# A change to a kernel

A Trainium2 kernel in Tile. Each change is traced through the code before it is run; then its result is given, and at the end why.

## The inputs

From the reference program:

~~~python
kernel_name = 'mk_conv_attn_hybrid_d4_conv_nhwc128_c1eae9'
~~~

The reference program's inputs, by name, type and shape:

~~~text
x: float32 [2, 64, 64, 128]
L0_conv_W_in: float32 [512, 128]
L0_conv_conv_w: float32 [256, 1, 3, 3]
L0_conv_conv_b: float32 [256]
L0_conv_x_proj_w: float32 [4, 40, 256]
L0_conv_dt_proj_w: float32 [4, 256, 8]
L0_conv_dt_proj_b: float32 [4, 256]
L0_conv_A_logs: float32 [1024, 16]
L0_conv_Ds: float32 [1024]
L0_conv_ln_w: float32 [256]
L0_conv_ln_b: float32 [256]
L0_conv_W_out: float32 [128, 256]
L1_conv_kernel: float32 [3, 3, 128, 128]
L1_conv_bias: float32 [128]
L1_conv_offset_w: float32 [3, 3, 128, 18]
L1_conv_offset_b: float32 [18]
L2_attn_W_in: float32 [128, 512]
L2_attn_W_delta: float32 [256, 256]
L2_attn_W_B: float32 [256, 256]
L2_attn_W_C: float32 [256, 256]
L2_attn_W_out: float32 [256, 128]
L2_attn_A: float32 [256, 256]
L2_attn_D: float32 [256]
L2_ffn_sigma: float32 [16]
L2_ffn_phi: float32 [4096, 16]
L2_ffn_M_u: float32 [4, 3, 128, 128]
L2_ffn_M_phi_plus: float32 [4, 16, 128, 128]
L2_ffn_M_phi_minus: float32 [4, 16, 128, 128]
L2_ffn_log_weights: float32 [4]
L2_ffn_gumbel: float32 [4]
L3_attn_Wq: float32 [128, 128]
L3_attn_bq: float32 [128]
L3_attn_Wk: float32 [128, 128]
L3_attn_bk: float32 [128]
L3_attn_Wv: float32 [128, 128]
L3_attn_bv: float32 [128]
L3_ffn_gate_w: float32 [64, 128]
L3_ffn_gate_b: float32 [64]
L3_ffn_weight1: float32 [64, 129, 512]
L3_ffn_weight2: float32 [64, 513, 128]
~~~

## The kernel

This version passes the check below. Parts that the changes do not touch are left out, as marked.

~~~python
from contextlib import ExitStack
import numpy as np
import concourse.bass as bass
import concourse.tile as tile
from concourse import mybir
from concourse.masks import make_identity
F32 = mybir.dt.float32
I32 = mybir.dt.int32
BF16 = mybir.dt.bfloat16
AF = mybir.ActivationFunctionType
ALU = mybir.AluOpType
AX = mybir.AxisListType
PSUM = bass.MemoryType.PSUM
DRAM = bass.MemoryType.DRAM
P = 128
B, HH, WW, C = 2, 64, 64, 128
L = HH * WW
NT = B * L // P
NTB = L // P
N = 512
PV = dict(conv_w=(0, 18), conv_b=(18, 2), dt_b=(20, 8), a_log=(28, 128), ds=(156, 8), ln_w=(164, 2), ln_b=(166, 2), bq=(168, 1), gate_b=(169, 1))
NPV = 170
RV = dict(offset_b=(0, 18), bias1=(18, 128), bkv=(146, 256), log_w=(402, 4), gumbel=(406, 4), sigma=(410, 16))
NRV = 426
PAD = 512
NPHI = PAD + L // 2
TS = 67
class Ctx:
    def __init__(self, tc, ins, pool):
        self.tc, self.nc, self.ins = tc, tc.nc, ins
        nc = tc.nc
        self.ident = pool.tile([P, P], F32, name="ident")
        make_identity(nc, self.ident)
        self.pv = pool.tile([P, NPV], F32, name="pv")
        nc.sync.dma_start(out=self.pv, in_=ins["pv"])
        self.rv = pool.tile([P, NRV], F32, name="rv")
        nc.sync.dma_start(out=self.rv, in_=ins["rv"][0].partition_broadcast(P))
        self.ones = pool.tile([1, P], F32, name="ones")
        nc.vector.memset(self.ones, 1.0)
        self.turn = 0
    def v(self, name):
        at, n = PV[name]
        return self.pv[:, at : at + n]
    def r(self, name):
        at, n = RV[name]
        return self.rv[:, at : at + n]
    def copy(self, out, in_):
        self.turn ^= 1
        if self.turn:
            self.nc.vector.tensor_copy(out, in_)
        else:
            self.nc.scalar.copy(out, in_)
def rsqrt(nc, pool, out, var, eps, shape, tag):
    v = pool.tile(shape, F32, name=f"{tag}_v", tag=f"{tag}_v")
    s = pool.tile(shape, F32, name=f"{tag}_s", tag=f"{tag}_s")
    nc.vector.tensor_scalar(v, var, eps, None, ALU.add)
    nc.scalar.activation(s, v, AF.Sqrt)
    nc.vector.reciprocal(out, s)
    nc.vector.tensor_tensor(s, out, out, ALU.mult)
    nc.vector.tensor_tensor(s, s, v, ALU.mult)
    nc.vector.tensor_scalar(s, s, -0.5, 1.5, ALU.mult, ALU.add)
    nc.vector.tensor_tensor(out, out, s, ALU.mult)
def to_channels(k, ps, out, tile_of, n):
    for g in range(0, n, 4):
        pt = ps.tile([P, N], F32, name="pt", tag="ps")
        for j in range(4):
            k.nc.tensor.transpose(pt[:, j * P : (j + 1) * P], tile_of(g + j), k.ident)
        k.copy(out[:, g * P : (g + 4) * P], pt)
def layernorm(k, pool, ps, t0, n, tag, xn=None, xt=None):
    nc = k.nc
    st = pool.tile([P, n, 6], F32, name=f"{tag}_st", tag=f"{tag}_st")
    mv = pool.tile([P, n, 2], F32, name=f"{tag}_mv", tag=f"{tag}_mv")
    rs = pool.tile([P, n], F32, name=f"{tag}_rs", tag=f"{tag}_rs")
# ... lines 74 to 77 left out
    def normalised(i):
        if xn is not None:
            o = xn[:, i, :]
        else:
            o = pool.tile([P, C], F32, name=f"{tag}_n", tag=f"{tag}_n", bufs=6)
        nc.vector.tensor_scalar(o, k.X[:, t0 + i, :], mv[:, i, 0:1], rs[:, i : i + 1], ALU.subtract, ALU.mult)
        return o
# ... lines 85 to 89 left out
def groupnorm(k, pool, ps, gmat, xt, tag):
    nc = k.nc
    st = pool.tile([P, 8, 6], F32, name=f"{tag}_st", tag=f"{tag}_st")
    mv = pool.tile([P, 2], F32, name=f"{tag}_mv", tag=f"{tag}_mv")
# ... lines 94 to 96 left out
    mg = pool.tile([P, 1], F32, name=f"{tag}_mg", tag=f"{tag}_mg")
    pm = ps.tile([P, N], F32, name="pm", tag="ps")
    nc.tensor.matmul(pm[:, 0:1], gmat, mv[:, 0:1], start=True, stop=True)
    nc.vector.tensor_copy(mg, pm[:, 0:1])
    q = pool.tile([P, 1], F32, name=f"{tag}_q", tag=f"{tag}_q")
# ... lines 102 to 104 left out
    pq = ps.tile([P, N], F32, name="pq", tag="ps")
    nc.tensor.matmul(pq[:, 0:1], gmat, q, start=True, stop=True)
    rs = pool.tile([P, 1], F32, name=f"{tag}_rs", tag=f"{tag}_rs")
    rsqrt(nc, pool, rs, pq[:, 0:1], 1e-5, [P, 1], tag)
    nc.vector.tensor_scalar(xt, xt, mg, rs, ALU.subtract, ALU.mult)
def zero_frame(nc, t):
    nc.gpsimd.memset(t[:, 0, :], 0.0)
    nc.gpsimd.memset(t[:, 65, :], 0.0)
    nc.gpsimd.memset(t[:, 1:65, 0:1], 0.0)
    nc.gpsimd.memset(t[:, 1:65, 65:66], 0.0)
def layer0(k):
    tc, nc, ins, X = k.tc, k.nc, k.ins, k.X
    T = N
    NC = L // T
    with ExitStack() as es:
        enter = es.enter_context
        cst = enter(tc.tile_pool(name="l0c", bufs=1))
        big = enter(tc.tile_pool(name="l0b", bufs=1))
        dr = enter(tc.tile_pool(name="l0d", bufs=1, space=DRAM))
        w_xp = cst.tile([P, 2, 4, P], F32, name="w_xp")
        nc.sync.dma_start(out=w_xp, in_=ins["xp0"].rearrange("(a p) k c -> p a k c", p=P))
        w_dt = cst.tile([P, 4, 256], F32, name="w_dt")
        nc.sync.dma_start(out=w_dt[96:104], in_=ins["dtw0"])
        sel = cst.tile([80, 16, P], BF16, name="sel")
# ... lines 129 to 131 left out
        w_out = cst.tile([P, 2, C], F32, name="w_out")
        nc.sync.dma_start(out=w_out, in_=ins["w_out0"].rearrange("(a p) c -> p a c", p=P))
        w_ow = cst.tile([P, 2, C], F32, name="w_ow")
        w_ob = cst.tile([P, 2, C], F32, name="w_ob")
# ... lines 136 to 138 left out
        mean_w = cst.tile([P, P], F32, name="mean_w")
        nc.vector.memset(mean_w, 1.0 / 256)
        an = cst.tile([P, 8, 16], F32, name="an")
        nc.scalar.activation(an.rearrange("p a n -> p (a n)"), k.v("a_log"), AF.Exp)
        nc.vector.tensor_scalar(an, an, -1.0, None, ALU.mult)
        dd = cst.tile([P, 8, P], F32, name="dd")
        for i in range(8):
            nc.vector.tensor_scalar(dd[:, i, :], k.ident, k.v("ds")[:, i : i + 1], None, ALU.mult)
        U = big.tile([P, 2, L], F32, name="U")
        zs = dr.tile([2, P, B * L], F32, name="zs")
        for b in range(B):
            Xb = X[:, b * NTB : (b + 1) * NTB, :]
            with ExitStack() as e2:
                pre = e2.enter_context(tc.tile_pool(name=f"l0p{b}", bufs=1))
                wk = e2.enter_context(tc.tile_pool(name=f"l0w{b}", bufs=3))
                ps = e2.enter_context(tc.tile_pool(name=f"l0ps{b}", bufs=6, space=PSUM))
                gmat = pre.tile([P, P], F32, name="gmat")
                nc.sync.dma_start(out=gmat, in_=ins["gmat"])
                w_in = pre.tile([P, 512], F32, name="w_in")
                nc.sync.dma_start(out=w_in, in_=ins["w_in0"])
                xt = pre.tile([P, L], F32, name="xt")
                to_channels(k, ps, xt, lambda i: Xb[:, i, :], NTB)
                groupnorm(k, pre, ps, gmat, xt, "gn")
                for h in range(2):
                    for q in range(8):
                        pz = ps.tile([P, N], F32, name="pz", tag="ps")
                        nc.tensor.matmul(pz, w_in[:, 256 + h * P : 256 + (h + 1) * P], xt[:, q * N : (q + 1) * N], start=True, stop=True)
                        z = wk.tile([P, N], F32, name="z")
                        nc.scalar.activation(z, pz, AF.Silu)
                        nc.sync.dma_start(out=zs[h, :, b * L + q * N : b * L + (q + 1) * N], in_=z)
                KT = 3
                dw = pre.tile([P, 2, KT, P], F32, name="dw")
# ... lines 171 to 173 left out
                for h in range(2):
                    xp = pre.tile([P, 66, 66], F32, name="xp", bufs=2)
                    zero_frame(nc, xp)
                    for q in range(8):
                        px = ps.tile([P, N], F32, name="px", tag="ps")
                        nc.tensor.matmul(px, w_in[:, h * P : (h + 1) * P], xt[:, q * N : (q + 1) * N], start=True, stop=True)
                        k.copy(xp[:, 1 + 8 * q : 9 + 8 * q, 1:65], px.rearrange("p (h w) -> p h w", w=WW))
                    for q in range(8):
                        tap = lambda t: xp[:, 8 * q + t // 3 : 8 * q + t // 3 + 8, t % 3 : t % 3 + WW]
                        cw = lambda t: k.v("conv_w")[:, h * 9 + t : h * 9 + t + 1]
                        sv = wk.tile([P, 8, WW], F32, name="sv")
# ... lines 185 to 187 left out
                        pc = ps.tile([P, N], F32, name="pc", tag="ps")
# ... lines 189 to 193 left out
            Y = yb.enter_context(tc.tile_pool(name=f"l0y{b}", bufs=1)).tile([P, 2, L], F32, name="Y")
            with ExitStack() as e2:
                ch = e2.enter_context(tc.tile_pool(name=f"l0h{b}", bufs=2))
                sm = e2.enter_context(tc.tile_pool(name=f"l0s{b}", bufs=1))
                wk = e2.enter_context(tc.tile_pool(name=f"l0k{b}", bufs=3))
                bcp = e2.enter_context(tc.tile_pool(name=f"l0e{b}", bufs=2, space=DRAM))
                ps = e2.enter_context(tc.tile_pool(name=f"l0ys{b}", bufs=1, space=PSUM))
                pc_ = e2.enter_context(tc.tile_pool(name=f"l0yc{b}", bufs=1, space=PSUM))
                pa = e2.enter_context(tc.tile_pool(name=f"l0ya{b}", bufs=1, space=PSUM))
                py = e2.enter_context(tc.tile_pool(name=f"l0yp{b}", bufs=1, space=PSUM))
                stt = sm.tile([P, 16, 2], F32, name="stt")
                dAs = [pa.tile([P, 2, T], F32, name=f"dA{i}") for i in range(2)]
                def prologue(kk, c, got):
                    uc = ch.tile([P, 2, T], F32, name="uc")
                    for h in range(2):
                        if kk % 2:
                            src = U[:, h, :].rearrange("p (g i w j) -> p w g j i", g=4, i=16, w=4)[:, c // 2, 2 * (c % 2) : 2 * (c % 2) + 2]
                            for g in range(2):
                                nc.scalar.copy(uc[:, h, g * 256 : (g + 1) * 256].rearrange("p (j i) -> p j i", j=16), src[:, g])
                        else:
                            src = U[:, h, (c // 2) * 1024 : (c // 2 + 1) * 1024].rearrange("p (i w j) -> p w i j", i=16, w=4)
                            for g in range(2):
                                nc.scalar.copy(uc[:, h, g * 256 : (g + 1) * 256].rearrange("p (i j) -> p i j", i=16), src[:, 2 * (c % 2) + g])
                        yield
                    px = ps.tile([P, N], F32, name="pd", tag="ps")
# ... lines 219 to 221 left out
                    xd = ch.tile([P, T], F32, name="xd")
                    nc.scalar.copy(xd, px)
                    bc = bcp.tile([16, T], F32, name="bc")
                    nc.sync.dma_start(out=bc, in_=xd[112:128, :])
                    cs = ch.tile([80, T], BF16, name="cs")
                    nc.scalar.copy(cs, xd[:80])
                    dt = ch.tile([P, 2, T], F32, name="dt")
                    du = ch.tile([P, 2, T], F32, name="du")
                    e = sm.tile([P, 2, T], F32, name="e")
                    u = sm.tile([P, 2, T], F32, name="u")
                    for h in range(2):
                        bias = k.v("dt_b")[:, kk * 2 + h : kk * 2 + h + 1]
                        pd = ps.tile([P, N], F32, name="pd", tag="ps")
                        nc.tensor.matmul(pd, w_dt[96:104, kk, h * P : (h + 1) * P], xd[96:104, :], start=True, stop=True)
                        yield
                        if h == 1:
                            yield
                            r = sm.tile([80, T], F32, name="r")
# ... lines 240 to 263 left out
                    ea = ch.tile([P, 16, 2], F32, name="ea")
# ... lines 265 to 273 left out
                def spread(bc, q):
                    br = wk.tile([P, 4, T], F32, name="br", bufs=2)
                    nc.sync.dma_start(out=br, in_=bc[4 * q : 4 * q + 4, :].partition_broadcast(P))
                    return br
                def c_row(cs, n):
                    o = pc_.tile([P, T], F32, name="pcn")
                    nc.tensor.matmul(o, sel[:, n, :], cs, start=True, stop=True)
                    return o
                def add_up(kk, c, yp):
                    for h in range(2):
                        if kk % 2:
                            o = Y[:, h, :].rearrange("p (i w) -> p w i", w=WW)[:, 8 * c : 8 * (c + 1), :]
                            nc.vector.tensor_tensor(o, yp[:, h, :].rearrange("p (w i) -> p w i", w=8), o, ALU.add)
                        else:
                            o = Y[:, h, c * T : (c + 1) * T]
                            if kk == 0:
                                nc.scalar.copy(o, yp[:, h, :])
                            else:
                                nc.vector.tensor_tensor(o, yp[:, h, :], o, ALU.add)
                with tc.manual_schedule():
                    rows, pcn, last, save = spread(ready[0][1], 0), c_row(ready[0][2], 0), None, None
                    soon = []
                    for it, (kk, ci) in enumerate(todo):
                        c = at(it)[1]
                        uc, bc, cs, dt, du, ea = ready.pop()
                        f = T - 1 if kk >= 2 else 0
                        rest = slice(0, T - 1) if kk >= 2 else slice(1, T)
                        if ci == 0:
                            for t in dAs:
                                nc.vector.memset(t[:, :, f : f + 1], 0.0)
                        if it == 0:
                            soon.append(prologue(*at(1), ready))
                        s_ = slice(None, None, -1) if kk >= 2 else slice(None)
                        for n in range(16):
                            if n % 4 == 0:
                                br = rows
                            S = wk.tile([P, 2, T], F32, name="S", bufs=4)
                            nc.gpsimd.tensor_tensor(S, du, br[:, n % 4, :].unsqueeze(1).to_broadcast([P, 2, T]), ALU.mult)
                            if ci > 0:
                                if n in (0, 2):
                                    m = slice(0, 14) if n == 0 else slice(14, 16)
                                    nc.gpsimd.tensor_tensor(stt[:, m], stt[:, m], ea[:, m], ALU.mult)
                                nc.gpsimd.tensor_tensor(S[:, :, f], S[:, :, f], stt[:, n, :], ALU.add)
# ... lines 317 to 320 left out
                            nc.vector.tensor_tensor_scan(flat, dflat, flat, 0.0, ALU.mult, ALU.add)
                            if save is not None:
                                nc.scalar.copy(*save)
                                save = None
                            if ci < NC - 1:
                                save = stt[:, n, :], (S[:, :, 0] if kk >= 2 else S[:, :, T - 1])
                            if n == 0:
                                if last is not None:
                                    add_up(*last)
                                yp = py.tile([P, 2, T], F32, name="yp")
                                for h in range(2):
                                    nc.tensor.matmul(yp[:, h, :], dd[:, kk * 2 + h, :], uc[:, h, :], start=True, stop=False)
                                last = kk, c, yp
                            M = wk.tile([P, 2, T], F32, name="M")
                            nc.vector.tensor_tensor(M, S, pcn.unsqueeze(1).to_broadcast([P, 2, T]), ALU.mult)
                            if n == 12 and it + 2 < len(todo):
                                soon.append(prologue(*at(it + 2), ready))
                            for steps in soon:
                                next(steps, None)
                            if n == 14 and it + 1 < len(todo):
                                for _ in soon.pop(0):
                                    pass
                            if n < 15:
                                pcn = c_row(cs, n + 1)
                            elif ready:
                                pcn = c_row(ready[0][2], 0)
                            if n % 4 == 2:
                                if n < 14:
                                    rows = spread(bc, n // 4 + 1)
                                elif ready:
                                    rows = spread(ready[0][1], 0)
                            for h in range(2):
                                nc.tensor.matmul(yp[:, h, :], k.ident, M[:, h, :], start=False, stop=n == 15)
                    add_up(*last)
            with ExitStack() as e2:
                wk = e2.enter_context(tc.tile_pool(name=f"l0f{b}", bufs=3))
                ps = e2.enter_context(tc.tile_pool(name=f"l0fs{b}", bufs=6, space=PSUM))
                def centred(q):
                    s = slice(q * N, (q + 1) * N)
                    zt = wk.tile([P, 2, N], F32, name="zt")
                    nc.sync.dma_start(out=zt, in_=zs[:, :, b * L + q * N : b * L + (q + 1) * N].rearrange("h p t -> p h t"))
                    pm = ps.tile([P, N], F32, name="pm", tag="ps")
                    for h in range(2):
                        nc.tensor.matmul(pm, mean_w, Y[:, h, s], start=h == 0, stop=h == 1)
                    sq = wk.tile([P, 2, N], F32, name="sq")
# ... lines 366 to 370 left out
                def projected(q, zt, sq):
                    pv = ps.tile([P, N], F32, name="pv", tag="ps")
# ... lines 373 to 375 left out
                    rs = wk.tile([P, 4], F32, name="rs")
                    rsqrt(nc, wk, rs, pv[:, :4], 1e-5, [P, 4], "yn")
                    po = ps.tile([P, 4, C], F32, name="po", tag="ps")
                    pb = ps.tile([P, 4, C], F32, name="pb", tag="ps")
# ... lines 380 to 395 left out
def zero_table(k, pool, table):
    nc = k.nc
    z = pool.tile([P, 4 * 4 * C], F32, name="zero")
# ... lines 399 to 408 left out
def layer1(k, table, mix):
    tc, nc, ins, X = k.tc, k.nc, k.ins, k.X
    with ExitStack() as es:
        enter = es.enter_context
        cst = enter(tc.tile_pool(name="l1c", bufs=1))
        gp = enter(tc.tile_pool(name="l1g", bufs=4))
        wk = enter(tc.tile_pool(name="l1w", bufs=2))
        ps = enter(tc.tile_pool(name="l1ps", bufs=3, space=PSUM))
        gs = enter(tc.tile_pool(name="l1gs", bufs=3, space=PSUM))
        po_ = enter(tc.tile_pool(name="l1go", bufs=2, space=PSUM))
        over = enter(ExitStack())
        pre = over.enter_context(tc.tile_pool(name="l1p", bufs=1))
        w_k = cst.tile([P, 9, C], F32, name="w_k")
        nc.sync.dma_start(out=w_k, in_=ins["kern1"].rearrange("t c f -> c t f"))
        gmat = cst.tile([P, P], F32, name="gmat1")
        nc.sync.dma_start(out=gmat, in_=ins["gmat"])
        w_o = cst.tile([P, 9, 32], F32, name="w_o")
# ... lines 426 to 429 left out
        for b in range(B):
            bases.append(pre.tile([P, 2, NTB, 9], F32, name="base", bufs=2))
            nc.sync.dma_start(out=bases[b], in_=ins["base"][:, :, b * NTB : (b + 1) * NTB, :])
        for b in range(B):
            Xb = X[:, b * NTB : (b + 1) * NTB, :]
            xt = pre.tile([P, L], F32, name="xt1")
            to_channels(k, ps, xt, lambda i: Xb[:, i, :], NTB)
            nc.vector.tensor_tensor(Xb, Xb, k.r("bias1").unsqueeze(1).to_broadcast([P, NTB, C]), ALU.add)
            xp = pre.tile([P, 66, 66], F32, name="xp1")
# ... lines 439 to 441 left out
            xk = pre.tile([P, NTB, C], F32, name="xk")
            for g in range(0, NTB, 4):
                pt = ps.tile([P, N], F32, name="pt1", tag="ps")
# ... lines 445 to 454 left out
            off = pre.tile([P, NTB, 18], F32, name="off")
            for g in range(2):
                po = ps.tile([P, N], F32, name="po1", tag="ps")
# ... lines 458 to 462 left out
                ot = pre.tile([P, N], F32, name="ot1", bufs=2)
                k.copy(ot, po)
                pt = ps.tile([P, N], F32, name="pt2", tag="ps")
# ... lines 466 to 474 left out
            cell = pre.tile([P, 2, NTB, 9], F32, name="cell")
            frac = pre.tile([P, 2, NTB, 9], F32, name="frac")
            rest = pre.tile([P, 2, NTB, 9], F32, name="rest")
            pt = pre.tile([P, NTB, 9], F32, name="point")
            ti = pre.tile([P, NTB, 9], I32, name="ti")
            tf = pre.tile([P, NTB, 9], F32, name="tf")
# ... lines 481 to 492 left out
            idx = cst.tile([P, NTB * 9], I32, name=f"idx{b}")
            nc.vector.tensor_copy(idx, tf.rearrange("p t o -> p (t o)"))
            wt = cst.tile([P, NTB * 9, 4], F32, name=f"wt{b}")
# ... lines 496 to 502 left out
        for t in range(NT):
# ... lines 504 to 506 left out
            G = gp.tile([P, 9, 4 * C], F32, name="G")
# ... lines 508 to 514 left out
            V = G.rearrange("p o (q c) -> p (o q) c", c=C)
            nc.vector.tensor_tensor(V, V, wts[b][:, i * 9 : (i + 1) * 9, :].rearrange("p o q -> p (o q)").unsqueeze(2).to_broadcast([P, 36, C]), ALU.mult)
            vt = wk.tile([P, 9 * P], F32, name="vt")
            for g, n in ((0, 4), (4, 4), (8, 1)):
                pv = gs.tile([P, N], F32, name="pv1")
# ... lines 520 to 523 left out
            po = po_.tile([P, C], F32, name="po2")
# ... lines 525 to 527 left out
def norm_tokens(k, rs, sh):
    tc, nc, X = k.tc, k.nc, k.X
    with tc.tile_pool(name="l2n", bufs=1) as pre:
        st = pre.tile([P, NT, 6], F32, name="st6")
        mv = pre.tile([P, NT, 2], F32, name="mv2")
        for i in range(NT):
            nc.vector.bn_stats(st[:, i, :], X[:, i, :])
            nc.vector.bn_aggr(mv[:, i, :], st[:, i, :])
        rsqrt(nc, pre, rs, mv[:, :, 1], 1e-5, [P, NT], "ln2")
        nc.vector.scalar_tensor_tensor(sh, mv[:, :, 0], -1.0, rs, ALU.mult, ALU.mult)
DW = 257
def mixing_weights(k, dr):
    tc, nc, ins = k.tc, k.nc, k.ins
    wdr = dr.tile([4, 16, P, 2 * C], F32, name="wdr")
    mdr = dr.tile([4, P, 3 * C], F32, name="mdr")
    def work(es):
        cst = es.enter_context(tc.tile_pool(name="f2c", bufs=1))
        wp = es.enter_context(tc.tile_pool(name="f2w", bufs=2))
        w4 = cst.tile([P, 4], F32, name="w4")
        y4 = cst.tile([P, 4], F32, name="y4")
        h4 = cst.tile([P, 4], F32, name="h4")
        t4 = cst.tile([P, 4], F32, name="t4")
        one = cst.tile([P, 2], F32, name="one")
# ... lines 551 to 566 left out
        sg = cst.tile([P, 16], F32, name="sg")
        rt = cst.tile([P, 16], F32, name="rt")
        iv = cst.tile([P, 16], F32, name="iv")
# ... lines 570 to 578 left out
        def segments(out, m):
            nc.vector.tensor_scalar(out[:, 3], m[:, 0], w4[:, 0:1], None, ALU.mult)
            for i in range(1, 4):
                nc.vector.scalar_tensor_tensor(out[:, 3 - i], m[:, i], w4[:, i : i + 1], out[:, 4 - i], ALU.mult, ALU.add)
        mu = cst.tile([P, 4, 3 * C], F32, name="mu")
        nc.sync.dma_start(out=mu.rearrange("d i (t e) -> d i t e", e=C), in_=ins["mu2"].rearrange("i t d e -> d i t e"))
        mus = cst.tile([P, 4, 3 * C], F32, name="mus")
        segments(mus, mu)
        nc.sync.dma_start(out=mdr.rearrange("g d e -> d g e"), in_=mus)
        for f in range(16):
            m = wp.tile([P, 4, 2, C], F32, name="m")
            nc.sync.dma_start(out=m[:, :, 0, :], in_=ins["mpp2"][:, f].rearrange("i d e -> d i e"))
            nc.sync.dma_start(out=m[:, :, 1, :], in_=ins["mpm2"][:, f].rearrange("i d e -> d i e"))
            s = wp.tile([P, 4, 2, C], F32, name="smf")
            segments(s, m)
            nc.vector.tensor_scalar(s, s, sg[:, f : f + 1], None, ALU.mult)
            w = wp.tile([P, 4, 2, C], F32, name="wf")
# ... lines 596 to 599 left out
def layer2(k, x1, x3, rs, sh, wdr, mdr):
    tc, nc, ins = k.tc, k.nc, k.ins
    T = N
    NB = T // P
    NCH = L // T
    DG = 8
    NG = 256 // DG
    R = 4
    HKW = 2 * (13 * P + DW)
    with ExitStack() as es:
        enter = es.enter_context
        cst = enter(tc.tile_pool(name="l2c", bufs=1))
        gc = enter(tc.tile_pool(name="l2g", bufs=2))
        sm = enter(tc.tile_pool(name="l2s", bufs=1))
        rp = enter(tc.tile_pool(name="l2r", bufs=3))
        sp = enter(tc.tile_pool(name="l2h", bufs=3))
        zp = enter(tc.tile_pool(name="l2z", bufs=2))
        fp = enter(tc.tile_pool(name="l2f", bufs=3))
        ddr = enter(tc.tile_pool(name="l2d", bufs=2, space=DRAM))
        pa = enter(tc.tile_pool(name="l2pa", bufs=3, space=PSUM))
        pz_ = enter(tc.tile_pool(name="l2pz", bufs=1, space=PSUM))
        ps = enter(tc.tile_pool(name="l2ps", bufs=1, space=PSUM))
        pf = enter(tc.tile_pool(name="l2pf", bufs=2, space=PSUM))
        pc = enter(tc.tile_pool(name="l2pc", bufs=1, space=PSUM))
        dr1 = enter(tc.tile_pool(name="l2x", bufs=1, space=DRAM))
        x2 = dr1.tile([B * L, C], F32, name="x2")
        w_in = cst.tile([P, 512], F32, name="w_in2")
        nc.sync.dma_start(out=w_in, in_=ins["w_in2"])
        a_t = cst.tile([P, 2, 256], F32, name="a_t")
        w_o = cst.tile([P, 2, C], F32, name="w_o2")
        for dst, src in ((a_t, "a2"), (w_o, "w_out2")):
            nc.sync.dma_start(out=dst, in_=ins[src].rearrange("(a p) c -> p a c", p=P))
        state = cst.tile([P, 2, 256], F32, name="state")
        perm = cst.tile([P, 2, 64], F32, name="perm")
        for a in range(2):
            nc.vector.tensor_copy(perm[:, a, :], k.ident[:, a::2][:, ::-1])
        ur = cst.tile([P, 2, 16, C], F32, name="ur")
        hk = cst.tile([P, HKW], F32, name="hk")
        halo = cst.tile([P, 2], F32, name="halo")
        def chunk(x, b, c):
            t0 = b * L + c * T
            return x[t0 : t0 + T, :].rearrange("(i p) c -> p i c", p=P)
        def prologue(b, c, got):
            xi = sm.tile([P, NB, C], F32, name="xi", tag="s2")
            nc.sync.dma_start(out=xi, in_=chunk(x1, b, c))
            for _ in range(4):
                yield
            pt = ps.tile([P, N], F32, name="pt", tag="ps")
            for j in range(NB):
                i = b * NTB + c * NB + j
                o = sm.tile([P, C], F32, name="xn", bufs=2)
                nc.scalar.activation(o, xi[:, j, :], AF.Identity, bias=sh[:, i : i + 1], scale=rs[:, i : i + 1])
                nc.tensor.transpose(pt[:, j * P : (j + 1) * P], o, k.ident)
                yield
            xt = sm.tile([P, T], F32, name="xt2", tag="s2")
            nc.scalar.copy(xt, pt)
            xtd = ddr.tile([P, T], F32, name="xtd")
            nc.sync.dma_start(out=xtd, in_=xt)
            yield
            xs = sm.tile([P, 2, N], F32, name="xs", tag="s4")
            for h in range(2):
                px = ps.tile([P, N], F32, name="px2", tag="ps")
                nc.tensor.matmul(px, w_in[:, h * P : (h + 1) * P], xt, start=True, stop=True)
                yield
                nc.scalar.copy(xs[:, h, :], px)
            ea = cst.tile([P, 2, 256], F32, name="ea")
            g = gc.tile([P, 2, T], F32, name="g")
            cv = gc.tile([P, 2, T], F32, name="cv")
            drow = ddr.tile([256, T], F32, name="drow")
            for w_, what in (("w_delta2", 0), ("w_b2", 1), ("w_c2", 2)):
                w = cst.tile([P, 2, 256], F32, name="w")
                nc.sync.dma_start(out=w, in_=ins[w_].rearrange("(a p) c -> p a c", p=P))
                yield
                yield
                if what == 0:
                    pd = ps.tile([P, N], F32, name="pd0", tag="ps")
                    for i in range(2):
                        nc.tensor.matmul(pd[:, :256], xs[:, i, 0:1].to_broadcast([P, P]), w[:, i, :], start=i == 0, stop=i == 1)
                    yield
                    yield
                    nc.vector.tensor_tensor(ea, a_t, pd[:, :256].unsqueeze(1).to_broadcast([P, 2, 256]), ALU.mult)
                    yield
                    nc.scalar.activation(ea, ea, AF.Exp)
                for h in range(2):
                    pw = ps.tile([P, N], F32, name="pw2", tag="ps")
                    for i in range(2):
                        nc.tensor.matmul(pw, w[:, i, h * P : (h + 1) * P], xs[:, i, :], start=i == 0, stop=i == 1)
                    yield
                    yield
                    if what == 0:
                        d = sm.tile([P, N], F32, name="d", tag="s2")
                        nc.scalar.copy(d, pw)
                        nc.sync.dma_start(out=drow[h * P : (h + 1) * P, :], in_=d)
                    elif what == 1:
                        nc.vector.tensor_tensor(g[:, h, :], pw, xs[:, h, :], ALU.mult)
                    else:
                        nc.scalar.copy(cv[:, h, :], pw)
            got.append((xtd, g, cv, drow, ea))
        def epilogue(b, c, xtd, zd):
            def load_xt(q2):
                xt = sm.tile([P, 2 * P], F32, name="xt3", tag="s2")
                nc.sync.dma_start(out=xt, in_=xtd[:, q2 * P : (q2 + 2) * P])
                return xt
            xt = load_xt(0)
            y = sm.tile([P, NG * NB, DG], F32, name="y2", tag="s4")
# ... lines 705 to 708 left out
            for q2 in range(0, NB, 2):
# ... lines 710 to 713 left out
                pg = ps.tile([P, 2, 256], F32, name="pg", tag="ps")
# ... lines 715 to 717 left out
                zt = sm.tile([P, 2, 256], F32, name="zt2", tag="s2")
# ... lines 719 to 726 left out
                pt = ps.tile([P, N], F32, name="pty", tag="ps")
# ... lines 728 to 731 left out
                yt = sm.tile([P, 2, 2, P], F32, name="yt2", tag="s2")
                nc.scalar.copy(yt.rearrange("p q h t -> p (q h t)"), pt)
                yield
                po = ps.tile([P, N], F32, name="po3", tag="ps")
# ... lines 736 to 738 left out
                o = sm.tile([P, 2, C], F32, name="xo", tag="s2")
# ... lines 740 to 745 left out
        def inputs(b, c, box):
            xu = sm.tile([P, NB, C], F32, name="xu", tag="s2b")
# ... lines 748 to 750 left out
            st = sm.tile([P, NB, 6], F32, name="stf")
            mv = sm.tile([P, NB, 2], F32, name="mvf")
            v = sm.tile([P, NB, 4], F32, name="vf")
# ... lines 754 to 777 left out
            pt = ps.tile([P, N], F32, name="ptf", tag="ps")
# ... lines 779 to 781 left out
            xc = sm.tile([P, 2 + T], F32, name="xc")
# ... lines 783 to 789 left out
            pr = ps.tile([P, 2, 2, C], F32, name="pr", tag="ps")
# ... lines 791 to 797 left out
        def convolve(b, c, lo, hi, box):
# ... lines 799 to 806 left out
            def hslot(i):
                return hk[:, i % slots * wh : (i % slots + 1) * wh]
            def load_h(i):
                if np_ > 0 and i < len(todo):
                    row = ins["phi2"][todo[i][0], todo[i][1], 0:1]
                    at = t0 - (lo + np_ - 1) * P + PAD - P
                    nc.sync.dma_start(out=hslot(i), in_=bass.AP(row.tensor, row.offset + at, [[1, P], [1, wh]]))
            def load_d(i):
                if near and i < len(todo):
                    f, o = todo[i]
                    t = fp.tile([P, DW], F32, name="hd")
                    row = ins["phi2"][f, o, 0:1]
                    nc.sync.dma_start(out=t, in_=bass.AP(row.tensor, row.offset + PAD - P, [[1, P], [1, DW]]))
                    ds[i] = t
            def load_m(f):
                if f < 16:
                    ms[f] = fp.tile([P, 2, C], F32, name="mw", bufs=2)
                    nc.sync.dma_start(out=ms[f], in_=wdr[seg, f].rearrange("d (l e) -> d l e", e=C))
# ... lines 825 to 834 left out
            if "acc" not in box:
                box["acc"] = pc.tile([P, 2, 256], F32, name="acc")
# ... lines 837 to 839 left out
            def behind():
                while late and now[0] > late[0][0]:
                    _, f, o, e = late.pop(0)
                    nc.tensor.matmul(acc.rearrange("p a s -> p (a s)"), ms[f][:, o, :], e, start=box["first"], stop="whole" in box and (f, o) == todo[-1])
                    box["first"] = False
                    if o == 1:
                        load_m(f + 2)
                while full and now[0] >= full[0][0] + 3:
                    _, f, o, pe = full.pop(0)
                    e = fp.tile([P, N], F32, name="e", bufs=2)
                    nc.scalar.copy(e, pe.rearrange("p a s -> p (a s)"))
                    late.append((now[0], f, o, e))
            load_m(1)
            n4 = 0
            for ui, (f, o) in enumerate(todo):
# ... lines 855 to 865 left out
                pe = pf.tile([P, 2, 256], F32, name="pef")
# ... lines 867 to 878 left out
        def partial(b, c, lo, hi):
            box = {"whole": True}
            yield from convolve(b, c, lo, hi, box)
            e = fp.tile([P, N], F32, name="e", bufs=2)
            nc.scalar.copy(e, box["acc"].rearrange("p a s -> p (a s)"))
            part = dr1.tile([P, N], F32, name=f"part{b}_{c}_{lo}")
            nc.sync.dma_start(out=part, in_=e)
            boxes[b, c].setdefault("parts", []).append(part)
            yield 1
        def close(b, c, box):
            acc, xc = box["acc"], box["xc"]
            mw = fp.tile([P, N], F32, name="e", bufs=2)
# ... lines 891 to 893 left out
            for part in box.get("parts", ()):
                parts.append(fp.tile([P, N], F32, name="e", bufs=2))
# ... lines 896 to 902 left out
            o = fp.tile([P, N], F32, name="e", bufs=2)
            nc.scalar.copy(o.rearrange("p (s a) -> p a s", a=2), acc)
            open_.pop()
            od = ddr.tile([P, N], F32, name="od")
# ... lines 907 to 909 left out
        def finish(b, c, od):
            o = sm.tile([P, N], F32, name="of", tag="s2")
# ... lines 912 to 914 left out
            pt = ps.tile([P, N], F32, name="pto", tag="ps")
# ... lines 916 to 918 left out
            xo = sm.tile([P, NB, C], F32, name="xf", tag="s2b")
# ... lines 920 to 926 left out
        todo = [(b, c) for b in range(B) for c in range(NCH)]
        boxes = {i: {} for i in todo}
        rows, Ss, ready, side, back, open_ = {}, {}, {}, [], [], []
# ... lines 930 to 932 left out
        def step(q):
            while q:
                n = next(q[0], q)
                if n is not q:
                    return n
                q.pop(0)
        def outputs(b, c, xtd, zd):
            box = boxes[b, c]
            back.extend([convolve(b, c, first(b, c) if b == 0 else 2 * c, 2 * c + 2, box), close(b, c, box)])
            back.extend(partial(b, *what) for what in ahead.get((b, c), ()))
            if b == 1 and c + 1 < NCH:
                back.append(convolve(b, c + 1, first(b, c + 1), 2 * c + 2, boxes[b, c + 1]))
            yield from epilogue(b, c, xtd, zd)
            while open_:
                yield
            open_.append(box)
            yield from inputs(b, c, box)
        def advance(q):
            q[:] = [gen for gen in q if next(gen, q) is not q]
        def load_row(r):
            i, r = divmod(r, 256 // R)
            if i < len(todo):
                row = rp.tile([P, R, T], F32, name="row")
                nc.sync.dma_start(out=row, in_=ready[i][3][r * R : (r + 1) * R, :].partition_broadcast(P))
                rows[i, r] = row
        def make_inputs(r):
            i, r = divmod(r, 256 // R)
            if i < len(todo):
                d = r * R
                gi, q = divmod(d, DG)
                if q == 0:
                    Ss[i, gi] = sp.tile([P, 2, DG, T], F32, name="S")
                S = Ss[i, gi][:, :, q : q + R, :]
# ... lines 966 to 972 left out
        def contract(i, gi, zd):
# ... lines 974 to 976 left out
            for q2 in range(0, NB, 2):
                Z = pz_.tile([P, 2, DG, 32], F32, name="Z")
# ... lines 979 to 987 left out
                ze = zp.tile([P, 2, 32, DG], F32, name="ze")
# ... lines 989 to 992 left out
        with tc.manual_schedule():
# ... lines 994 to 1001 left out
            for i, (b, c) in enumerate(todo):
                _, g, cv, drow, ea = ready[i]
                zd = ddr.tile([NG, NB, P, 32, DG], F32, name="zd")
                if i + 1 < len(todo):
                    pro = prologue(*todo[i + 1], got)
                for gi in range(NG):
                    for j in range(DG):
# ... lines 1009 to 1013 left out
                        S = Ss[i, gi]
                        row = rows[i, d // R]
                        for h in range(2):
                            dA = pa.tile([P, T], F32, name="dA2")
# ... lines 1018 to 1050 left out
def layer3a(k):
    tc, nc, ins, X = k.tc, k.nc, k.ins, k.X
    with ExitStack() as es:
        enter = es.enter_context
        cst = enter(tc.tile_pool(name="a3c", bufs=1))
        pool = enter(tc.tile_pool(name="a3p", bufs=2))
        wk = enter(tc.tile_pool(name="a3w", bufs=4))
        ps = enter(tc.tile_pool(name="a3ps", bufs=6, space=PSUM))
        pk = enter(tc.tile_pool(name="a3pk", bufs=2, space=PSUM))
        wq = cst.tile([P, C], F32, name="wq")
        nc.sync.dma_start(out=wq, in_=ins["wq3"])
        wkv = cst.tile([P, 2, C], F32, name="wkv")
        nc.sync.dma_start(out=wkv[:, 0, :], in_=ins["wk3"])
        nc.sync.dma_start(out=wkv[:, 1, :], in_=ins["wv3"])
        for b in range(B):
            xt = pool.tile([P, L], F32, name="xt3")
            layernorm(k, pool, ps, b * NTB, NTB, "ln3", xt=xt)
            qt = pool.tile([P, L], F32, name="qt")
            for q in range(8):
                s = slice(q * N, (q + 1) * N)
                pq = ps.tile([P, N], F32, name="pq3", tag="ps")
                nc.tensor.matmul(pq, wq, xt[:, s], start=True, stop=True)
                nc.scalar.activation(qt[:, s], pq, AF.Exp, bias=k.v("bq"))
            kvp = pk.tile([P, C], F32, name="kvp")
            for i in range(NTB):
                pkv = ps.tile([P, 2, C], F32, name="pkv", tag="ps")
                flat = pkv.rearrange("p a c -> p (a c)")
                nc.tensor.matmul(flat, xt[:, i * P : (i + 1) * P], wkv.rearrange("p a c -> p (a c)"), start=True, stop=True)
                kv = wk.tile([P, 2, C], F32, name="kv")
# ... lines 1080 to 1082 left out
            kvs = pool.tile([P, C], F32, name="kvs")
            nc.vector.tensor_copy(kvs, kvp)
            for g in range(0, NTB, 4):
                po = ps.tile([P, N], F32, name="po4", tag="ps")
# ... lines 1087 to 1090 left out
def layer3f(k, out):
    tc, nc, ins, X = k.tc, k.nc, k.ins, k.X
    NE, EG, HF = 64, 8, 512
    with ExitStack() as es:
        enter = es.enter_context
        cst = enter(tc.tile_pool(name="m3c", bufs=1))
        wp1 = enter(tc.tile_pool(name="m3w1", bufs=4))
        G = cst.tile([P, L], F32, name="G3")
        xw = cst.tile([P, NE, 32], F32, name="xw")
        nc.gpsimd.memset(xw, 0.0)
        def load(pool, name, g):
            w = pool.tile([P, EG, HF], F32, name=name)
            nc.sync.dma_start(out=w, in_=ins[name][:, g * EG : (g + 1) * EG, :])
            return w
        w1 = {g: load(wp1, "w1", g) for g in range(4)}
        with ExitStack() as e2:
            pre = e2.enter_context(tc.tile_pool(name="m3p", bufs=1))
            ps = e2.enter_context(tc.tile_pool(name="m3ps", bufs=6, space=PSUM))
            pa = e2.enter_context(tc.tile_pool(name="m3pa", bufs=1, space=PSUM))
            xn = pre.tile([P, NT, C], F32, name="xn3")
            gw = pre.tile([P, B, P], F32, name="gw")
# ... lines 1112 to 1115 left out
            for b in range(B):
                xt = pre.tile([P, L], F32, name="xt4", bufs=2)
                layernorm(k, pre, ps, b * NTB, NTB, "ln4", xn=xn[:, b * NTB : (b + 1) * NTB, :], xt=xt)
                xts.append(xt)
            lg = pre.tile([P, L], F32, name="lg")
            for q in range(8):
                s = slice(q * N, (q + 1) * N)
                pl = ps.tile([P, N], F32, name="pl", tag="ps")
# ... lines 1124 to 1126 left out
            m8 = pre.tile([P, 8], F32, name="m8")
# ... lines 1128 to 1130 left out
            sm = pre.tile([P, 4], F32, name="sm3")
# ... lines 1132 to 1135 left out
            gt = pre.tile([P, NTB, P], F32, name="gt", tag="xt4", bufs=2)
            to_channels(k, ps, gt.rearrange("p i e -> p (i e)"), lambda i: G[:, i * P : (i + 1) * P], NTB)
            pp = pa.tile([P, P], F32, name="pp")
# ... lines 1139 to 1142 left out
        cst2 = enter(tc.tile_pool(name="m3d", bufs=1))
        b1 = cst2.tile([P, NE, 4], F32, name="b1")
        nc.scalar.dma_start(out=b1, in_=ins["b1"])
        b2 = cst2.tile([P, C], F32, name="b2")
        nc.scalar.dma_start(out=b2, in_=ins["b2"])
        sel8 = cst2.tile([P, 8], F32, name="sel8")
        nc.scalar.dma_start(out=sel8, in_=ins["sel8"])
        sel2 = cst2.tile([P, NE // 4, P], F32, name="sel2")
        nc.scalar.dma_start(out=sel2, in_=ins["sel2"])
        hz = [cst2.tile([P, EG, 4, 32], F32, name=f"hz{i}") for i in range(2)]
        for h in hz:
            nc.gpsimd.memset(h, 0.0)
        wp2 = enter(tc.tile_pool(name="m3w2", bufs=3))
        wk = enter(tc.tile_pool(name="m3k", bufs=3))
        ph_ = enter(tc.tile_pool(name="m3ph", bufs=3, space=PSUM))
        pg_ = enter(tc.tile_pool(name="m3pg", bufs=2, space=PSUM))
        po_ = enter(tc.tile_pool(name="m3po", bufs=2, space=PSUM))
        pe_ = enter(tc.tile_pool(name="m3pe", bufs=1, space=PSUM))
        poe = pe_.tile([P, C], F32, name="poe")
        w2 = {g: load(wp2, "w2", g) for g in range(3)}
        for g in range(NE // EG):
            if g + 4 < NE // EG:
                w1[g + 4] = load(wp1, "w1", g + 4)
            ph = pg_.tile([P, EG, 4, B], F32, name="phid")
            for q in range(2):
                pt = ph_.tile([P, HF], F32, name="ph1")
                for i in range(4):
                    nc.tensor.matmul(pt[32 * i : 32 * i + 32, :], xw[:, g * EG + 4 * q + i, :], w1[g][:, 4 * q + i, :], start=True, stop=True)
                hs = wk.tile([P, HF], F32, name="hs")
# ... lines 1172 to 1174 left out
            hid = wk.tile([P, EG, 4, B], F32, name="hid")
# ... lines 1176 to 1178 left out
            po = po_.tile([P, 2, C], F32, name="pout")
# ... lines 1180 to 1185 left out
            os = wk.tile([P, 2, C], F32, name="os")
# ... lines 1187 to 1189 left out
        oe = cst2.tile([P, B, C], F32, name="oe")
# ... lines 1191 to 1195 left out
        for b in range(B):
            for g in range(0, NTB, 4):
                py = ph_.tile([P, N], F32, name="py5", tag="ph1")
# ... lines 1199 to 1203 left out
STAGES = ("0", "1", "2a", "2f", "3a", "3f")
def tokens(x):
    return x.rearrange("(i p) c -> p i c", p=P)
def move(nc, dst, src):
    for g in range(0, NT, 8):
        nc.sync.dma_start(out=dst[:, g : g + 8, :], in_=src[:, g : g + 8, :])
def kernel_body(tc, ins, out, stages=STAGES):
    nc = tc.nc
    with ExitStack() as es:
        pool = es.enter_context(tc.tile_pool(name="top", bufs=1))
        dr = es.enter_context(tc.tile_pool(name="topd", bufs=1, space=DRAM))
        k = Ctx(tc, ins, pool)
        x = ins["x"]
        two = "2a" in stages or "2f" in stages
        if two:
            rs = pool.tile([P, NT], F32, name="rs2")
            sh = pool.tile([P, NT], F32, name="sh2")
        if two or "0" in stages or "1" in stages:
            with tc.tile_pool(name="x01", bufs=1) as xp:
                k.X = xp.tile([P, NT, C], F32, name="X")
                move(nc, k.X, tokens(x))
                if "1" in stages:
                    table = [dr.tile([TS * TS, 4 * C], F32, name=f"table{b}") for b in range(B)]
                    with tc.tile_pool(name="zt", bufs=1) as zp:
                        zero_table(k, zp, table)
                mix = None
                if two:
                    weights, mix = mixing_weights(k, dr)
                if "0" in stages:
                    layer0(k)
                if "1" in stages:
                    layer1(k, table, mix)
                elif two:
                    with ExitStack() as e2:
                        mix(e2)
                if two:
                    norm_tokens(k, rs, sh)
                x = dr.tile([B * L, C], F32, name="x1")
                move(nc, tokens(x), k.X)
        if two:
            x3 = dr.tile([B * L, C], F32, name="x3")
            layer2(k, x, x3, rs, sh, *weights)
            x = x3
        with tc.tile_pool(name="x3", bufs=1) as xp:
            k.X = xp.tile([P, NT, C], F32, name="X")
            move(nc, k.X, tokens(x))
            if "3a" in stages:
                layer3a(k)
            if "3f" in stages:
                layer3f(k, out)
            else:
                move(nc, tokens(out), k.X)
def laid_out(i):
    def cols(a):
        a = np.asarray(a)
        a = a.reshape(a.shape[0] // P, P, -1)
        return a.transpose(1, 0, 2).reshape(P, -1)
    pv = {
# ... lines 1262 to 1269 left out
        "gate_b": np.tile(np.asarray(i["L3_ffn_gate_b"]), 2).reshape(P, 1),
# ... lines 1271 to 1335 left out
def kernel(**inputs):
# ... lines 1337 to 1340 left out
    for name, a in laid_out(inputs).items():
        arrays[f"in_{name}_dram"] = a
        ins[name] = nc.dram_tensor(f"in_{name}_dram", a.shape, mybir.dt.from_np(a.dtype), kind="ExternalInput").ap()
    out = nc.dram_tensor("out_0_dram", (B * L, C), F32, kind="ExternalOutput").ap()
# ... lines 1345 to 1349 left out
~~~

## The check

Each version is built for the chip and then run in the instruction-level simulator with its race detector on. The run must end, and the outputs must be finite and agree with the reference within bounds. A version can fail by a data race, a semaphore race, a deadlock, NaN or inf, wrong values, a read of memory that it has not written, or a refusal by the build. The simulator fills memory that was never written with NaN and refuses most reads of bytes that still belong to an earlier tile. Tile gives a tile its slot at its first write; tiles of one tag take their slots in the order in which the code first writes them, while other ready work may be reordered; a deadlock over slots is found when the kernel is built.

## Change 1, to the kernel above

~~~diff
--- before.py
+++ after.py
@@ -290,9 +290,16 @@
                                 nc.scalar.copy(o, yp[:, h, :])
                             else:
                                 nc.vector.tensor_tensor(o, yp[:, h, :], o, ALU.add)
+                def weigh(S, yp, n, then=None):
+                    M = wk.tile([P, 2, T], F32, name="M")
+                    nc.vector.tensor_tensor(M, S, pcn.unsqueeze(1).to_broadcast([P, 2, T]), ALU.mult)
+                    row = c_row(*then) if then is not None else None
+                    for h in range(2):
+                        nc.tensor.matmul(yp[:, h, :], k.ident, M[:, h, :], start=False, stop=n == 15)
+                    return row
                 with tc.manual_schedule():
                     rows, pcn, last, save = spread(ready[0][1], 0), c_row(ready[0][2], 0), None, None
-                    soon = []
+                    soon, behind = [], None
                     for it, (kk, ci) in enumerate(todo):
                         c = at(it)[1]
                         uc, bc, cs, dt, du, ea = ready.pop()
@@ -307,7 +314,7 @@
                         for n in range(16):
                             if n % 4 == 0:
                                 br = rows
-                            S = wk.tile([P, 2, T], F32, name="S", bufs=4)
+                            S = wk.tile([P, 2, T], F32, name="S", bufs=5)
                             nc.gpsimd.tensor_tensor(S, du, br[:, n % 4, :].unsqueeze(1).to_broadcast([P, 2, T]), ALU.mult)
                             if ci > 0:
                                 if n in (0, 2):
@@ -324,15 +331,16 @@
                                 save = None
                             if ci < NC - 1:
                                 save = stt[:, n, :], (S[:, :, 0] if kk >= 2 else S[:, :, T - 1])
-                            if n == 0:
+                            if n == 1:
                                 if last is not None:
                                     add_up(*last)
                                 yp = py.tile([P, 2, T], F32, name="yp")
                                 for h in range(2):
                                     nc.tensor.matmul(yp[:, h, :], dd[:, kk * 2 + h, :], uc[:, h, :], start=True, stop=False)
                                 last = kk, c, yp
-                            M = wk.tile([P, 2, T], F32, name="M")
-                            nc.vector.tensor_tensor(M, S, pcn.unsqueeze(1).to_broadcast([P, 2, T]), ALU.mult)
+                            if behind is not None:
+                                pcn = weigh(behind, yp, (n - 1) % 16, (cs, n))
+                            behind = S
                             if n == 12 and it + 2 < len(todo):
                                 soon.append(prologue(*at(it + 2), ready))
                             for steps in soon:
@@ -340,17 +348,12 @@
                             if n == 14 and it + 1 < len(todo):
                                 for _ in soon.pop(0):
                                     pass
-                            if n < 15:
-                                pcn = c_row(cs, n + 1)
-                            elif ready:
-                                pcn = c_row(ready[0][2], 0)
                             if n % 4 == 2:
                                 if n < 14:
                                     rows = spread(bc, n // 4 + 1)
                                 elif ready:
                                     rows = spread(ready[0][1], 0)
-                            for h in range(2):
-                                nc.tensor.matmul(yp[:, h, :], k.ident, M[:, h, :], start=False, stop=n == 15)
+                    weigh(behind, yp, 15)
                     add_up(*last)
             with ExitStack() as e2:
                 wk = e2.enter_context(tc.tile_pool(name=f"l0f{b}", bufs=3))
~~~

### Trace

1. The diff, hunk by hunk.
- Hunk 1: adds `weigh(S, yp, n, then)`: allocates `M` (pool `wk`, tag `M`, 3 slots), multiplies `S` by `pcn` on VectorE, issues `c_row(*then)` (pool `pc_`, tag `pcn`, 1 slot), then two matmuls into `yp[:, h, :]` with `start=False, stop=n == 15`. Adds `behind = None`.
- Hunk 2: tag `S` goes from 4 to 5 slots of `[P, 2, T]` fp32.
- Hunk 3: `add_up(*last)`, the allocation of `yp` (pool `py`, 1 slot, 2 banks) and its `start=True` matmuls move from `n == 0` to `n == 1`. The inline `M` becomes `pcn = weigh(behind, yp, (n - 1) % 16, (cs, n))`, followed by `behind = S`.
- Hunk 4: removes the inline `c_row` calls and the inline `yp` matmuls, and adds `weigh(behind, yp, 15)` before the final `add_up(*last)`.

2. Names. Does `weigh` see the current `pcn`? It is a variable of `layer0`, read by closure at call time. The loop rebinds it only when `weigh` returns, so inside the call it is the previous row. Is `yp` unbound at the first call? At it=0, n=0 `behind` is None, so there is no call. At n=1 the `if n == 1` block stands above the call and binds `yp`.

3. First trip, it=0. Before the loop `pcn = c_row(ready[0][2], 0)` gives C0.
- n=0: S0 is scanned; `behind = S0`.
- n=1: `last` is None. `yp` gets `dd @ uc` with `start=True` for h=0 and h=1. Each half is 512 fp32, one bank. Then `weigh(S0, yp, 0, (cs, 1))`: M = S0·C0, new row C1.
- n=2: `weigh(S1, yp, 1, (cs, 2))`: S1·C1, new row C2.
- n=15: `weigh(S14, yp, 14, (cs, 15))`: S14·C14, new row C15, `stop` false.
Each state meets its own row.

4. The seam between trips, it=1.
- n=0: `cs` is now the new chunk's, `yp` is still the old tile, `behind` is the old S15 and `pcn` the old C15. `(0 - 1) % 16 = 15`, so `stop=True`. The old `yp` then holds 16 terms plus the `dd` term. The new row is `c_row(cs, 0)` of the new chunk, which is what the removed `c_row(ready[0][2], 0)` produced.
- n=1: `add_up(*last)` reads the old `yp` with the old `kk, c`, after the closing matmuls in program order. A new `yp` is allocated and started, and `weigh(S0, yp, 0, ...)` adds into it.
A middle trip repeats this pattern unchanged, including a change of `kk`, because `last` carries its own `kk, c`.

5. Last trip. After n=15, `weigh(behind, yp, 15)` uses C15 with `then=None`, closes the group, and `add_up(*last)` drains it. `behind` and `last` are reset for each `b` inside the `with`. No term is lost or counted twice.

6. Written-bits of `yp`. The Trainium skill, "PSUM — Partial Sum Buffer", states that a first matmul clears the bits of its own bank only, and that MATMULs start and complete in program order. The `c_row` matmul has `start=True` but writes the `pcn` tile in another pool and bank. The new `yp` start is issued after the old group's `stop` matmuls and after `add_up`. No open group loses its bits.

7. One slot for `pcn`: is there a cycle? In `weigh`, `tensor_tensor(M, S, pcn...)` is the only reader of C(n-1), and it is traced before `c_row` writes C(n). On VectorE the order per trip is scan(n), then M(n-1). M(n-1) needs C(n-1), issued on TensorE one trip earlier, which for the `pcn` slot waited only for M(n-2). On TensorE the order is c_row(n), then the `yp` matmuls of M(n-1); both wait for M(n-1). The chain only points backwards.

8. One slot for `yp`. The `start=True` matmuls at n=1 wait for `add_up` to release the old tile. For kk>0 `add_up` is on VectorE after scan(1), and it needs the `stop` matmuls traced at n=0, which need M(15), earlier on VectorE. For kk=0 it is `nc.scalar.copy`. Ahead of it on ScalarE stand, among others, the `save` copy, which needs a scan already issued, and prologue steps traced at n=0 or before. Those steps' matmuls precede the new `yp` start on TensorE. Nothing ahead waits on something traced later.

9. Lifetimes of `S`. S(n) is written by GpSimd at trip n, read by the `save` copy at trip n+1 and by M at trip n+1. With 5 slots, S(n+5) takes the slot of S(n), whose readers were traced four trips earlier. `M` has 3 slots, each written and read within one `weigh` call.

10. Lifetimes of `uc` and `cs` (pool `ch`, 2 slots), since their reads moved. `uc` of trip it is now read at n=1. The tile that reuses its slot is written by `prologue(*at(it + 2))`, which is appended at n=12, well after that read. `cs` of trip it has its last read at n=15, `c_row(cs, 15)`, where it was n=14 before. Does the prologue for it+2 write its `cs` before that? The printed lines show yields after h=0 (n=12) and after h=1 (n=13). The step at n=14 resumes at `px`, and lines 219 to 221 are left out. With no yield there, `nc.scalar.copy(cs, xd[:80])` would be traced at n=14 before `c_row(cs, 15)`. In the old code `c_row(cs, 15)` at n=14 also came after `next(steps, None)`. The new order adds one more generator step, the one at n=14 being followed at n=15 by `weigh` before `next`. In both versions the steps before `c_row(cs, 15)` are those of n=12, 13 and 14: old, at the end of n=14; new, at n=15 ahead of its `next`. The set of prologue instructions ahead on TensorE is identical, so the move adds no prologue matmul in front of the releasing read. The drain `soon.pop(0)` at n=14 precedes it in both as well.

11. VectorE neighbours. M takes one SBUF input and one PSUM input, legal under the one-PSUM-input rule, and the output is SBUF. The removed blocks carried no explicit waits; Tile derives them from the same tiles.

12. SBUF space. The fifth `S` slot adds 2·512·4 = 4096 bytes per partition. Live bytes: X 32768, U 32768, Y 32768; top 512+680+1704+512 = 3408, plus `rs`, `sh` 512; `l0c` 4096+4096+4096+3072+512+512+4096 = 20480; `ch` 2·(4096+2048+1024+4096+4096+128) = 30976; `sm` 128+4096+4096+2048 = 10368; `wk` br 16384, S 20480, M 12288 = 49152. Total 213200 bytes, about 208.2 KiB. The Trainium skill, "SBUF — State Buffer", gives 224 KiB active and about 208 KiB usable, which is 212992 bytes. The passing version totals 209104 on the same count and fits. The new total is 208 bytes over. Lines 240 to 263 of `prologue` are left out; any tile there can only raise the total, as can padding.

13. Weighing. Data flow, accumulation and slot order all close. The one fault found is space: the printed tiles alone exceed 212992 bytes once `bufs=5` is set, while the old total left 3888 bytes, less than one slot. That margin also explains the old `bufs=4`. The limit is stated as approximate, which leaves some doubt. The forecast is a refusal by the build for lack of SBUF space.

Verdict before the run: the build refuses it (chance of passing: 36 in 100).

### Result

The version was refused by the build.

~~~text
ValueError: Not enough space for pool "l0k0" with 48 kb per partition, max_allocated=0 in MemoryType.SB. There was 47.59375 kb per partition left
  Pool allocated at kernel.py:198
  line 1349, in kernel: kernel_body(tc, ins, out)
  line 1215, in kernel_body: with ExitStack() as es:
~~~

## Trying a fix

Step 12 found this fault: pool "l0k0" is `wk` for b=0, its 49152 bytes are the message's 48 kb, and 47.59375 kb were left, 416 bytes too few. Giving `M`, now used only inside `weigh`, two slots frees 4096 bytes and keeps five for `S`.

~~~diff
--- before.py
+++ after.py
@@ -292,5 +292,5 @@
                                 nc.vector.tensor_tensor(o, yp[:, h, :], o, ALU.add)
                 def weigh(S, yp, n, then=None):
-                    M = wk.tile([P, 2, T], F32, name="M")
+                    M = wk.tile([P, 2, T], F32, name="M", bufs=2)
                     nc.vector.tensor_tensor(M, S, pcn.unsqueeze(1).to_broadcast([P, 2, T]), ALU.mult)
                     row = c_row(*then) if then is not None else None
~~~

The pool now needs 16384 + 20480 + 8192 = 45056 bytes, 44 kb, the size that fitted before the change. Each M waits for the `yp` matmuls of the M two calls earlier; those precede it in the trace, so two slots form no cycle. The main remaining risk is the later read of `cs` against the next prologue, whose left-out lines likely keep the old order. Chance of passing: 90 in 100.

The patched version passed the check.

The run confirms that the build accepts the pool and that `weigh` passes with two `M` slots; the patched version was not run on a chip. The patch cures the fault by lowering demand. It gives up the third `M` slot, but no product is held back by that: `c_row` for the next row stands on TensorE behind the `yp` matmuls of the call before, and matmuls complete in program order. So when an `M` has its row in the one `pcn` slot, the matmuls that read the `M` two calls earlier are already done. Setting `S` back to `bufs=4` would free as much, untested here. The forecast's remark on `cs` guesses at left-out lines.

## Why change 1 failed

The rule that decides the case is the one in the build's message: a pool reserves the slots of all its tags together, and the whole pool has to fit in what the open pools leave of each partition. Before the change `wk` needed 45056 bytes and fitted with 3680 spare. That protected these lines, but it is less than one 4096-byte slot of `S`, so a fifth slot had to be paid for by another tag or pool.

On a chip. The build refuses this version, so no program exists and nothing reaches a chip.

The trace in hindsight. The forecast was right. Step 12 decided it: its `wk` total, "49152", is the 48 kb of the message. One sentence of step 10 is false: "The new order adds one more generator step". As the rest of that step says, the steps ahead of `c_row(cs, 15)` are those of n=12, 13 and 14 in both orders.

The shortfall "208 bytes over" counted printed tiles only; the message gives 416. Likewise step 13's "left 3888 bytes" was an upper bound, and the real margin was 3680. The other 208 bytes are padding, left-out tiles or a usable limit a little under 212992 bytes; the message does not say which.

The result settles step 13's doubt over the approximate limit. Steps 10 and 12 rested on left-out lines of `prologue` and `layer0`; step 13's reason for the old `bufs=4` is a guess. The patched version keeps `weigh`'s order, the moved `yp` block and five slots of `S`, and it passes, which bears out the conclusions of steps 3 to 11 for the check, with `M` at two slots instead of step 9's three.

To carry over. When a change raises `bufs` on an SBUF tag, add up in bytes per partition the slots of every SBUF pool open together at the fullest point while that tag's pool is open, and compare the margin with the bytes that the change adds.
